# A change to a kernel

A Trainium2 kernel in raw Bass. Each change is traced through the code before it is run; then its result is given, and at the end why.

## The inputs

From the reference program:

~~~python
kernel_name = 'mk_decoder_postln_d1_seqx_r8_ee6d6b'
~~~

The reference program's inputs, by name, type and shape:

~~~text
x: float32 [2, 512, 128]
ctx_1024: float32 [2, 154, 128]
L0_attn_Wq: float32 [128, 128]
L0_attn_Wk: float32 [128, 128]
L0_attn_Wv: float32 [128, 128]
L0_attn_Wf: float32 [128, 16]
L0_attn_Wbet: float32 [128, 16]
L0_attn_Wo: float32 [128, 128]
L0_attn_delta: float32 [16]
L0_attn_lamb_params: float32 [128]
L0_attn_norm_weight: float32 [128]
L0_attn_gate_w1: float32 [128, 8]
L0_attn_gate_w2: float32 [8, 128]
L0_xattn_Wq: float32 [128, 128]
L0_xattn_bq: float32 [128]
L0_xattn_Wk: float32 [128, 128]
L0_xattn_bk: float32 [128]
L0_xattn_Wv: float32 [128, 128]
L0_xattn_bv: float32 [128]
L0_xattn_Wo: float32 [128, 128]
L0_xattn_bo: float32 [128]
L0_ffn_keys: float32 [16, 128]
L0_ffn_w1: float32 [16, 512, 128]
L0_ffn_b1: float32 [16, 512]
L0_ffn_w2: float32 [16, 128, 512]
L0_ffn_b2: float32 [16, 128]
L0_ffn_rw: float32 [16, 128]
L0_ffn_rb: float32 [16]
~~~

## The kernel

This version passes the check below. Parts that the changes do not touch are left out, as marked.

~~~python
from contextlib import ExitStack
import concourse.bass as bass
from concourse import mybir
F32 = mybir.dt.float32
F32R = mybir.dt.float32r
U32 = mybir.dt.uint32
ALU = mybir.AluOpType
ACT = mybir.ActivationFunctionType
AX = mybir.AxisListType
P = 128
B, S, D = 2, 512, 128
H, DH = 16, 8
TB = S // P
G = TB * H
C = 154
CR = C - P
NQ = H // 4
E, F = 16, 512
FC = F // P
TOPK = 4
LAMBDA_LOWER = 0.25
L2_EPS = 1e-6
NORM_EPS = 1e-5
SM_SCALE = DH ** -0.5
LNEXP = "natural_log_exp_and_others"
GELU_SET = "gelu_and_others"
def bc(ap, axis, n):
    v = ap.unsqueeze(axis)
    shape = list(v.shape)
    shape[axis] = n
    return v.broadcast_to(tuple(shape))
def decoder_layer(nc, xTok, xT, ctxT, wqkv, wsmall, gw2, wo, cols, rowsb, xw, keysrw, b2, w1T, w2T, b1T, consts, out):
    ctx = ExitStack()
    with ctx:
        def sb(name, shape, dt=F32):
            return ctx.enter_context(nc.sbuf_tensor(name, shape, dt))
        def sem(name):
            return ctx.enter_context(nc.semaphore(name))
        def f(ap):
            return ap.bitcast(F32)
        PS = ctx.enter_context(nc.psum_tensor("PS", [P, 8, 512], F32))
# ... lines 42 to 76 left out
        KS = sb("KS", [P, B, NQ, 4, C], F32R)
# ... lines 78 to 81 left out
        hid = sb("hid", [P, 2, FC, S])
        sq, qsq, beta, kinv, qtok, kbeta, prod, gateh = (hid[:, i // FC, i % FC, :] for i in range(2 * FC))
        gateh = gateh[0:DH, :]
        fgt = sb("fgt", [P, S])
# ... lines 86 to 91 left out
        M = sb("M", [P, DH, DH + 1, G])
        U = Akk[:].rearrange("p k (j g) -> p k j g", g=G)
# ... lines 94 to 108 left out
        QS = sb("QS", [P, NQ, S], F32R)
# ... lines 110 to 121 left out
        top8 = sb("top8", [P, TB, 8])
        idx8 = sb("idx8", [P, TB, 8], U32)
        idx4 = sb("idx4", [P, TB, TOPK])
        w4 = sb("w4", [P, TB, TOPK])
        wsum = sb("wsum", [P, TB])
        oneh = sb("oneh", [P, TB * TOPK, E])
        gates = sb("gates", [P, B * TB, E])
        gatesT = xsol[0:E, :]
        gslot = sb("gslot", [P, 2, TB])
        w1H = sb("w1H", [P, 2, F], F32R)
        w1L = sb("w1L", [P, 2, F], F32R)
        w1_sb = wrep[:, 0, :, :].rearrange("p j n -> p (j n)").rearrange("p (k n) -> p k n", k=2)
        w2_sb = wrep[:, 1, :, :].rearrange("p j n -> p (j n)").rearrange("p (k c n) -> p k c n", k=2, c=FC)
        b1_sb = sb("b1_sb", [P, 2, FC])
        fin = x_sb
        scratch = Pt[:].rearrange("p r s -> p (r s)")
        kx = scratch[:, 0:NQ * B * C].rearrange("p (q n) -> p q n", q=NQ)
        vx = scratch[:, NQ * B * C:NQ * B * C + 2 * B * D].rearrange("p (k b n) -> p k b n", k=2, b=B)
        kE = scratch[:, 4 * S - E:]
        scratch = Osb[:].rearrange("p q s -> p (q s)")
        kxS = scratch[:, 0:NQ * B * C].bitcast(F32R).rearrange("p (q n) -> p q n", q=NQ)
        ctxR = scratch[:, NQ * B * C:NQ * B * C + B * 4 * 32].rearrange("p (b a n) -> p b a n", b=B, a=4)
        softtmp = scratch[:, 4 * S - D:]
        names = """ld_first ld_attn ld_late kk_free pool_set wrepv_ready w3_ready ctxR_ready lamb_abs lamb_ln lamb_ready wrep_ready
        k_ready q_ready zb_ready zf_ready gh_ready g2_ready ksum_ready ksq_ready kcp_ready ghc_ready beta_ready
        f_ready gate_ready qsq_ready qcp_ready kinv_ready qinv_ready kvec_ready qss_ready qn_ready
        rep_ready rep_used eliminated zeros_ready kk_ready tr_ready m_ready solved qsT_ready okv_ready oT_ready og_ready
        ogsq_ready ogms_ready ogr_ready attn_ready attny_ready stats_ready rstd_ready x1_ready x1T_ready x1T_sb
        xq_ready qh_ready ql_ready ms_ready mx_ready nmx_ready nm_ready mh_ready qm_ready sc_ready p_ready pv_done
        ox_sb xt_ready on_ready onT_ready onT_sb xy_ready x2_ready x2T_ready x2H_ready x2L_ready lg_ready xsq_ready
        w4_diff w4_ready g_ready gT_ready gT_sb acc_in_ready acc_init keysq_ready key_ready kE_sb kx_ready kx_sb
        vx_ready vx_sb rc_ready ks_ready v_ready cE_ready kxS_ready pool_rows factor_row ws_ready gslot_ready
        dve_chain act_chain pool_chain h_ready gelu_ready y_ready acc_done out_done fin_ready"""
        s = {n: sem(n) for n in names.split()}
        ld_w1 = [sem(f"ld_w1_{i}") for i in range(2)]
        ld_w2 = [sem(f"ld_w2_{i}") for i in range(2)]
        ld_b1 = [sem(f"ld_b1_{i}") for i in range(2)]
        wh_ready = [sem(f"wh_ready_{i}") for i in range(2)]
        block = ctx.enter_context(nc.Block())
        N_FIRST, N_ATTN, N_LATE = 5, 12, 6
        FIRST = ["k", "q", "ksum", "zb", "zf", ("rep", 0), ("rep", 1), "gh", ("rep", 2), ("rep", 3), ("rep", 4), "g2",
                 ("rep", 5), ("rep", 6)]
        FRONT = (FIRST + [("rep", 7), ("rep", 8), ("rep", 9), ("tr", 0), ("tr", 1)]
                 + [item for m in range(2, 8) for item in (("rep", m + 8), ("tr", m))],
                 FIRST + [("tr", m) for m in range(4)] + [("rep", n) for n in range(7, DH + 4)]
                 + [("tr", m) for m in range(4, 8)] + [("rep", n) for n in range(DH + 4, 2 * DH)])
        def front_bank(b, item):
            return FRONT[b].index(item) % 4
        def front_read(item, b):
            if isinstance(item, tuple):
                kind, n = item
                return ("rep_used", 16 * b + n + 1) if kind == "rep" else ("m_ready", 8 * b + n + 1)
            return {"q": "qcp_ready", "k": "kcp_ready", "zb": "beta_ready", "zf": "f_ready", "ksum": "kinv_ready",
                    "gh": "ghc_ready", "g2": "gate_ready"}[item], b + 1
        def h_bank(b, n):
            return n % 2 if b == 0 else (0, 1, 6, 7)[n % 4]
        def y_bank(u):
            return 2 + u % 2
        TAIL = dict(solutions=21, head_outputs=22, head_squares=25, attn_projection=27, x1_rows=29,
                    x1_transposes=31, cross_queries=32, score_maxima=33, maxima=41, scores=44, head_rows=47,
                    norm_transposes=48, cross_projection=49, x2_rows=51, x2_transposes=53, logits=54,
                    weigh=55, gate_transposes=58, bias_rows=59)
        GATES_0 = 1
        POOL_ROW, POOL_COLUMNS = 5, 4
        def update_rows(engine, scratch, k, i0, i1, step, halves=(0, 1), signal="pool_rows"):
            ni, nj = i1 - i0, DH + 1 - i0
            upd = scratch[:, 0:ni * nj * G].rearrange("p (i j g) -> p i j g", i=ni, j=nj)
            if 0 in halves:
                step(engine.tensor_tensor(upd, bc(M[:, k, i0:i1, :], 2, nj), bc(U[:, k, i0 - 1:, :], 1, ni), ALU.mult))
            if 1 in halves:
                step(engine.tensor_tensor(M[:, i0:i1, i0:, :], M[:, i0:i1, i0:, :], upd, ALU.subtract), signal)
        @block.sync
        def _(sp):
            for n, (dst, src) in enumerate((
                    (wqkv_sb[:], wqkv), (xT_sb[:, 0], xT[:, 0]), (wsmall_sb[:], wsmall), (cols_sb[:], cols),
                    (const_sb[:, 0:2 * P], consts[:, 0:2 * P]), (gw2_sb[:], gw2), (rows_sb[:, 0:D], rowsb[0]),
                    (ctxT_sb[:], ctxT), (xT_sb[:, 1], xT[:, 1]), (const_sb[:, 2 * P:], consts[:, 2 * P:]),
                    (x_sb[:], xTok), (wo_sb[:], wo))):
                sp.dma_start(dst, src).then_inc(s["ld_first" if n < N_FIRST else "ld_attn"], 16)
            for dst, src in ((rows_sb[:, D:2 * D], rowsb[1]), (rows_sb[:, 2 * D:3 * D], rowsb[2]),
                             (rows_sb[:, 3 * D:], rowsb[3]), (xw_sb, xw), (keysrw_sb, keysrw), (b2_sb, b2)):
                sp.dma_start(dst[:], src).then_inc(s["ld_late"], 16)
            def of(t, e, names):
                return t[e] if isinstance(e, int) else t[bass.ds(e, 1)].rearrange(f"o p {names} -> (o p) {names}")
            def first_weights(k, e, done):
                sp.wait_ge(s["ws_ready"], done)
                sp.dma_start(w1_sb[:, k, :], of(w1T, e, "n")).then_inc(ld_w1[k], 16)
            def second_weights(k, e, done, gelus):
                sp.wait_ge(s["gelu_ready"], gelus)
                sp.dma_start(b1_sb[:, k, :], of(b1T, e, "n")).then_inc(ld_b1[k], 16)
                sp.wait_ge(s["y_ready"], done)
                sp.dma_start(w2_sb[:, k, :, :], of(w2T, e, "c n")).then_inc(ld_w2[k], 16)
            def loop_weights(b, i, k):
                second_weights(k, sp.snap(i * 2 + k), sp.snap(i * 2 + (E * b + k - 1)),
                               sp.snap(i * (2 * FC) + FC * (E * b + k - 1)))
                first_weights(k, sp.snap(i * 2 + (k + 2)), sp.snap(i * 2 + (E * b + k + 1)))
            sp.wait_ge(s["rep_used"], 24)
            for k in range(2):
                sp.dma_start(w1_sb[:, k, :], w1T[k]).then_inc(ld_w1[k], 16)
                sp.dma_start(b1_sb[:, k, :], b1T[k]).then_inc(ld_b1[k], 16)
            for k in range(2):
                first_weights(k, 2 + k, 1 + k)
            sp.wait_ge(s["rep_used"], 32)
            for k in range(2):
                sp.dma_start(w2_sb[:, k, :, :], w2T[k]).then_inc(ld_w2[k], 16)
            with sp.Fori(1, E // 2 - 1) as i:
                for k in range(2):
                    loop_weights(0, i, k)
            for k in range(2):
                second_weights(k, E - 2 + k, E - 3 + k, FC * (E - 3 + k))
                first_weights(k, k, E - 1 + k)
            with sp.Fori(0, E // 2 - 1) as i:
                for k in range(2):
                    loop_weights(1, i, k)
            for k in range(2):
                second_weights(k, E - 2 + k, 2 * E - 3 + k, FC * (2 * E - 3 + k))
            for b in range(B):
                sp.wait_ge(s["fin_ready"], TB * (b + 1))
                sp.dma_start(out[:, b], fin[:, b]).then_inc(s["out_done"], 16)
            sp.wait_ge(s["out_done"], 16 * B)
        @block.tensor
        def _(pe):
            mm = nc.tensor.matmul
            def inc(ins, name):
                ins.then_inc(s[name], 1)
            def keep_warm(bank, n):
                for _ in range(n):
                    mm(PS[:, bank, :], ident, xT_sb[:, 0, :], start=True, stop=True)
            def front(b, item):
                n = FRONT[b].index(item)
                bank = n % 4
                before = FRONT[b][bank:n:4]
                if before:
                    name, value = front_read(before[-1], b)
                    pe.wait_ge(s[name], value)
                elif b:
                    name, value = front_read(FRONT[b - 1][bank::4][-1], b - 1)
                    pe.wait_ge(s[name], value)
                xt = xT_sb[:, b, :]
                o = PS[:, bank, :]
                if item == "q":
                    for t in range(TB):
                        last = mm(o[:, t * P:(t + 1) * P], xt[:, t * P:(t + 1) * P], wq, start=True, stop=True)
                    inc(last, "q_ready")
                elif item == "k":
                    inc(mm(o, wqkv_sb[:, 1, :], xt, start=True, stop=True), "k_ready")
                elif item == "zb":
                    inc(mm(o, wfb[:, 1, :], xt, start=True, stop=True), "zb_ready")
                elif item == "zf":
                    inc(mm(o, wfb[:, 0, :], xt, start=True, stop=True), "zf_ready")
                elif item == "ksum":
                    pe.wait_ge(s["ksq_ready"], b + 1)
                    inc(mm(o, headones, sq, start=True, stop=True), "ksum_ready")
                elif item == "gh":
                    inc(mm(o[0:DH, :], gw1, xt, start=True, stop=True), "gh_ready")
                elif item == "g2":
                    pe.wait_ge(s["ghc_ready"], b + 1)
                    inc(mm(o, gw2_sb[:], gateh, start=True, stop=True), "g2_ready")
                elif item[0] == "rep":
                    kv, j = divmod(item[1], DH)
                    if (b, item) == (0, ("rep", DH)):
                        pe.wait_ge(s["wrepv_ready"], 1)
                    inc(mm(o, wrep[:, kv, j, :], xt, start=True, stop=True), "rep_ready")
                else:
                    half, t = divmod(item[1], TB)
                    pe.wait_ge(s["kk_ready"], DH * b + 4 * (half + 1))
                    for jj in range(4):
                        last = nc.tensor.transpose(o[:, jj * P:(jj + 1) * P],
                                                   Akk[:, 4 * half + jj, t * P:(t + 1) * P], ident)
                    inc(last, "tr_ready")
            def solutions(b):
                pe.wait_ge(s["solved"], b + 1)
                for t in range(TB):
                    last = nc.tensor.transpose(PS[:, 4, t * P:(t + 1) * P], xsol[:, t * P:(t + 1) * P], ident)
                inc(last, "qsT_ready")
            def head_outputs(b, js):
                for j in js:
                    pe.wait_ge(s["okv_ready"], DH * b + j + 1)
                    last = mm(PS[:, 5, :], sel[:, j, :], Akv[:, j, :], start=(j == 0), stop=(j == DH - 1))
                if j == DH - 1:
                    inc(last, "oT_ready")
            def head_squares(b):
                pe.wait_ge(s["ogsq_ready"], b + 1)
                inc(mm(PS[:, 6, :], headones, osq[:], start=True, stop=True), "ogms_ready")
            def attn_projection(b):
                pe.wait_ge(s["attn_ready"], b + 1)
                for t in range(TB):
                    last = mm(PS[:, 7, t * P:(t + 1) * P], attn[:, t * P:(t + 1) * P], wo_sb[:],
                              start=True, stop=True)
                inc(last, "attny_ready")
            def x1_transposes(b):
                pe.wait_ge(s["x1_ready"], TB * (b + 1))
                for t in range(TB):
                    last = nc.tensor.transpose(PS[:, 4, t * P:(t + 1) * P], x1[:, t, :], ident)
                inc(last, "x1T_ready")
            def cross_queries(b):
                pe.wait_ge(s["x1T_sb"], b + 1)
                for qd in (1, 2, 3, 0):
                    inc(mm(PS[0:96, 4 + qd, :], w3[:, 0, qd, :, :].rearrange("p r n -> p (r n)"), x1T[:],
                           start=True, stop=True), "xq_ready")
            def score_maxima(b, ns):
                for n in ns:
                    t, qd = divmod(n, NQ)
                    if n < 2:
                        pe.wait_ge(s["ql_ready"], NQ * (b + 1))
                    else:
                        pe.wait_ge(s["mx_ready"], NQ * TB * b + n - 1)
                    for k in range(2):
                        last = mm(PS[:, 4 + 2 * (n % 2) + k, 0:2 * C], QS[0:96, qd, t * P:(t + 1) * P],
                                  KS[0:96, b, qd, 2 * k:2 * k + 2, :].rearrange("p h c -> p (h c)"),
                                  start=True, stop=True)
                    inc(last, "ms_ready")
            def maxima_transposes(b):
                pe.wait_ge(s["nmx_ready"], b + 1)
                for t in range(TB):
                    last = nc.tensor.transpose(PS[:, 4, t * P:(t + 1) * P], nmx[:, t, :], ident)
                inc(last, "nm_ready")
            def scores(b, i):
                qd, st = divmod(i, 5)
                if i < 2:
                    pe.wait_ge(s["qm_ready"], b + 1)
                else:
                    pe.wait_ge(s["p_ready"], 20 * b + i - 1)
                keys = Kr[:, b, qd, :, :].rearrange("p a n -> p (a n)") if st == 0 else KS[:, b, qd, st - 1, 0:P]
                inc(mm(PS[:, 6 + i % 2, :], keys, QS[:, qd, :], start=True, stop=True), "sc_ready")
            def values(b, i):
# ... lines 348 to 351 left out
                if st == 0:
                    last = mm(PS[:, 4 + qd % 2, :], Vr[:, b, qd, :, :].rearrange("p a n -> p (a n)"),
                              Pt[:, i % 4, :], start=True, stop=False, skip_group_check=True)
                else:
                    a = st - 1
                    last = mm(PS[32 * a:32 * a + 32, 4 + qd % 2, :], Vm[:, b, 4 * qd + a, :], Pt[:, i % 4, :],
                              start=False, stop=True, tile_position=(0, 32 * a), skip_group_check=True)
                inc(last, "pv_done")
            def cross_step(b, i):
                values(b, i)
                if i < 18:
                    scores(b, i + 2)
            def head_rows(b):
                for t in range(TB):
                    pe.wait_ge(s["ox_sb"], NQ * (b + 1))
                    for qd in range(NQ):
                        last = nc.tensor.transpose(PS[:, 4 + t, qd * P:(qd + 1) * P],
                                                   Osb[:, qd, t * P:(t + 1) * P], ident)
                    inc(last, "xt_ready")
            def norm_transposes(b):
                pe.wait_ge(s["on_ready"], b + 1)
                for t in range(TB):
                    last = nc.tensor.transpose(
                        PS[:, 4, t * P:(t + 1) * P],
                        On[:, t * H:(t + 1) * H, :].rearrange("p h k -> p (h k)"), ident)
                inc(last, "onT_ready")
            def cross_projection(b):
                pe.wait_ge(s["onT_sb"], b + 1)
                for t in range(TB):
                    last = mm(PS[:, 5, t * P:(t + 1) * P], OnT[:, t * P:(t + 1) * P], xwo, start=True, stop=True)
                inc(last, "xy_ready")
            def x2_transposes(b):
                pe.wait_ge(s["x2_ready"], TB * (b + 1))
                for t in range(TB):
                    last = nc.tensor.transpose(PS[:, 6, t * P:(t + 1) * P], x2[:, b, t, :], ident)
                inc(last, "x2T_ready")
            def logits(b):
                pe.wait_ge(s["rc_ready"], 1)
                pe.wait_ge(s["x2L_ready"], b + 1)
                for t in range(TB):
                    o, blk = PS[:, 7, t * E:(t + 1) * E], slice(t * P, (t + 1) * P)
                    mm(o, x2H[:, b, blk], rcH[:], start=True, stop=False)
                    mm(o, x2H[:, b, blk], rcL[:], start=False, stop=False)
                    last = mm(o, x2L[:, b, blk], rcH[:], start=False, stop=True)
                inc(last, "lg_ready")
            def gate_transposes(b):
                pe.wait_ge(s["g_ready"], b + 1)
                for t in range(TB):
                    last = nc.tensor.transpose(PS[0:E, 4, t * P:(t + 1) * P], gates[:, b * TB + t, :], ident)
                inc(last, "gT_ready")
            def bias_rows(b):
                pe.wait_ge(s["gT_sb"], b + 1)
                for t in range(TB):
                    last = mm(PS[:, 5, t * P:(t + 1) * P], gatesT[:, t * P:(t + 1) * P], b2_sb[:], start=True, stop=True)
                inc(last, "acc_in_ready")
            def setup():
                pe.wait_ge(s["ld_late"], 16 * N_LATE)
                pe.wait_ge(s["w3_ready"], 1)
                pe.wait_ge(s["keysq_ready"], 1)
                inc(mm(PS[:, 4, 0:E], onesq[:], keysq[:], start=True, stop=True), "key_ready")
                pe.wait_ge(s["ctxR_ready"], 1)
                for b in range(B):
                    mm(PS[:, 5, b * D:(b + 1) * D], ctxT_sb[:, b, 0:P], xwv, start=True, stop=True)
# ... lines 415 to 424 left out
            def up_chunk(b, u, c, r=0):
                k, n = u % 2, FC * u + c
                if c == 0:
                    pe.wait_ge(s["ws_ready"], r + (E * b + u + 1))
                if b == 0 and n >= 2 or b == 1 and n < 2:
                    pe.wait_ge(s["gelu_ready"], FC * E * b + n - 1)
                elif b == 1 and n >= 4:
                    pe.wait_ge(s["gelu_ready"], r * FC + (FC * E * b + n - 3))
                o, blk = PS[:, h_bank(b, n), :], slice(c * P, (c + 1) * P)
                mm(o, w1H[:, k, blk], x2H[:, b, :], start=True, stop=False)
                mm(o, w1H[:, k, blk], x2L[:, b, :], start=False, stop=False)
                inc(mm(o, w1L[:, k, blk], x2H[:, b, :], start=False, stop=True), "h_ready")
            def down_block(b, u, t, r=0):
                if t == 0:
                    pe.wait_ge(ld_w2[u % 2], r * 8 + 16 * ((E * b + u) // 2 + 1))
                    pe.wait_ge(s["gelu_ready"], r * FC + FC * (E * b + u + 1))
                    if E * b + u >= 2:
                        pe.wait_ge(s["acc_done"], r * TB + TB * (E * b + u - 1))
                for c in range(FC):
                    last = mm(PS[:, y_bank(u), t * P:(t + 1) * P], hid[:, u % 2, c, t * P:(t + 1) * P],
                              w2_sb[:, u % 2, c, :], start=(c == 0), stop=(c == FC - 1))
                if t == TB - 1:
                    inc(last, "y_ready")
            pe.wait_ge(s["zeros_ready"], 1)
            for _ in range(3):
                mm(PS[:, 7, :], zeros[:, 0:P], zeros, start=True, stop=True)
            pe.wait_ge(s["ld_first"], 16 * N_FIRST)
            pe.wait_ge(s["wrep_ready"], 1)
            for item in FRONT[0][:5]:
                front(0, item)
            pe.wait_ge(s["wrep_ready"], 2)
            for item in FRONT[0][5:11]:
                front(0, item)
            pe.wait_ge(s["ld_attn"], 16 * (N_ATTN - N_FIRST))
            for item in FRONT[0][11:]:
                front(0, item)
            setup()
            for item in ("k", "q", "ksum", "zb", "zf", "gh", "g2"):
                front(1, item)
            pe.wait_ge(s["eliminated"], 1)
            for n in range(3):
                front(1, ("rep", n))
            solutions(0)
            head_outputs(0, range(DH))
            front(1, ("rep", 3))
            head_squares(0)
            front(1, ("rep", 4))
            front(1, ("rep", 5))
            attn_projection(0)
            front(1, ("rep", 6))
            x1_transposes(0)
            cross_queries(0)
            front(1, ("tr", 0))
            front(1, ("tr", 1))
            pe.wait_ge(s["ks_ready"], 1)
            early = {1: ("tr", 2), 3: ("tr", 3), 6: ("rep", 7), 8: ("rep", 8), 11: ("rep", 9)}
            for n in range(NQ * TB):
                score_maxima(0, (n,))
                if n in early:
                    front(1, early[n])
            maxima_transposes(0)
            front(1, ("rep", 10))
            keep_warm(5, 1)
            pe.wait_ge(s["v_ready"], 1)
# ... lines 489 to 492 left out
            for i in range(20):
                cross_step(0, i)
                if i in early:
                    front(1, early[i])
            head_rows(0)
            norm_transposes(0)
            cross_projection(0)
            front(1, ("rep", 15))
            x2_transposes(0)
            logits(0)
# ... lines 503 to 552 left out
        def _(act):
            A = nc.scalar.activation
            count = {}
            def step(ins, name="act_chain"):
                ins.then_inc(s[name], 1)
                count[name] = count.get(name, 0) + 1
                act.wait_ge(s[name], count[name])
            def copy(dst, src, name):
                step(nc.scalar.copy(dst, src), name)
            def norm_tables(norm):
                nc.scalar.preload_act_table_set(LNEXP)
                norm(1)
            def rsqrt(dst, src, name, scale=1.0, eps=L2_EPS):
                step(A(dst, src, ACT.Ln, bias=epst[:, 0:1] if eps == L2_EPS else epst[:, 1:2], scale=scale))
                step(A(dst, dst, ACT.Exp, scale=-0.5), name)
            def query_norms(b):
                act.wait_ge(s["qss_ready"], b + 1)
                rsqrt(qinv[:], qss[:], "qinv_ready")
            def front(b):
                bank = {x: PS[:, front_bank(b, x), :] for x in FRONT[b]}
                act.wait_ge(s["k_ready"], b + 1)
                step(A(sq, bank["k"], ACT.Square), "ksq_ready")
                if b:
                    act.wait_ge(s["kk_free"], b)
                copy(kbeta, bank["k"], "kcp_ready")
                act.wait_ge(s["q_ready"], b + 1)
                step(A(qsq, bank["q"], ACT.Square), "qsq_ready")
                act.wait_ge(s["ksum_ready"], b + 1)
                rsqrt(kinv, bank["ksum"], "kinv_ready")
                copy(qtok, bank["q"], "qcp_ready")
                if b == 0:
                    query_norms(b)
                act.wait_ge(s["zb_ready"], b + 1)
                step(A(beta, bank["zb"], ACT.Sigmoid), "beta_ready")
                act.wait_ge(s["zf_ready"], b + 1)
                step(A(fgt[:], bank["zf"], ACT.Sigmoid, bias=delta_col), "f_ready")
                act.wait_ge(s["gh_ready"], b + 1)
                copy(gateh, bank["gh"][0:DH, :], "ghc_ready")
                act.wait_ge(s["g2_ready"], b + 1)
                step(A(gateT[:, b, :], bank["g2"], ACT.Sigmoid), "gate_ready")
                nc.scalar.preload_act_table_set(LNEXP)
            def states(b, ms):
                for m in ms:
                    half, t = divmod(m, TB)
                    act.wait_ge(s["tr_ready"], 2 * TB * b + m + 1)
                    copy(M[:, :, 4 * half:4 * half + 4, t * H:(t + 1) * H].rearrange("p i j h -> p j h i"),
                         PS[:, front_bank(b, ("tr", m)), :].rearrange("p (j h i) -> p j h i", j=4, h=H), "m_ready")
            def head_squares(b):
                act.wait_ge(s["og_ready"], b + 1)
                step(A(osq[:], og[:], ACT.Square), "ogsq_ready")
            def head_norms(b):
                act.wait_ge(s["ogms_ready"], b + 1)
                rsqrt(orr[:], PS[:, 6, :], "ogr_ready", scale=1.0 / DH, eps=NORM_EPS)
            def layer_rstd(n):
                act.wait_ge(s["stats_ready"], n)
                rsqrt(rstd[:], mv[:, :, 1], "rstd_ready", eps=NORM_EPS)
            def x1_columns(b):
                act.wait_ge(s["x1T_ready"], b + 1)
                copy(x1T[:], PS[:, 4, :], "x1T_sb")
            def cross_queries(b):
                for n, qd in enumerate((1, 2, 3, 0)):
                    act.wait_ge(s["xq_ready"], NQ * b + n + 1)
                    step(A(QS[0:96, qd, :], PS[0:96, 4 + qd, :], ACT.Identity, bias=cols_sb[0:96, 3 + qd:4 + qd]),
                         "qh_ready")
            def maxima(b):
                act.wait_ge(s["nm_ready"], b + 1)
                act.wait_ge(s["v_ready"], B)
                copy(mh[96:P, :], PS[96:P, 4, :], "mh_ready")
            def exps(b, i):
                act.wait_ge(s["sc_ready"], 20 * b + i + 1)
                if i >= 4:
                    act.wait_ge(s["pv_done"], 20 * b + i - 3)
                step(A(Pt[:, i % 4, :], PS[:, 6 + i % 2, :], ACT.Exp, scale=SM_SCALE), "p_ready")
            def norm_columns(b):
                act.wait_ge(s["onT_ready"], b + 1)
                copy(OnT[:], PS[:, 4, :], "onT_sb")
            def token_squares(b):
                act.wait_ge(s["x2_ready"], TB * (b + 1))
                for t in range(TB):
                    step(A(osq[:, t * P:(t + 1) * P], x2[:, b, t, :], ACT.Square, accum_out=xsq[:, t:t + 1]),
                         "xsq_ready")
            def x2_columns(b):
                act.wait_ge(s["x2T_ready"], b + 1)
                copy(x2H[:, b, :], PS[:, 6, :], "x2H_ready")
            def top_weights(b):
                act.wait_ge(s["w4_diff"], b + 1)
                step(A(w4[:], w4[:], ACT.Exp), "w4_ready")
            def gate_columns(b):
                act.wait_ge(s["gT_ready"], b + 1)
                copy(gatesT, PS[0:E, 4, :], "gT_sb")
            def gelu_chunk(b, u, c, r=0):
                n = FC * u + c
                act.wait_ge(s["h_ready"], r * FC + (FC * E * b + n + 1))
                if c == 0:
                    act.wait_ge(ld_b1[u % 2], r * 8 + 16 * ((E * b + u) // 2 + 1))
                    if E * b + u >= 2:
                        act.wait_ge(s["y_ready"], r + (E * b + u - 1))
                A(hid[:, u % 2, c, :], PS[:, h_bank(b, n), :], ACT.Gelu, bias=b1_sb[:, u % 2, c:c + 1]).then_inc(
                    s["gelu_ready"], 1)
            nc.scalar.preload_act_table_set(LNEXP)
            act.wait_ge(s["pool_set"], 1)
            act.wait_ge(s["ld_first"], 16 * N_FIRST)
            front(0)
            act.wait_ge(s["ld_attn"], 16 * (N_ATTN - N_FIRST))
            step(A(softtmp, lamb_row, ACT.Abs))
            step(A(softtmp, softtmp, ACT.Exp, scale=-1.0))
            step(A(softtmp, softtmp, ACT.Ln, bias=1.0), "lamb_ln")
            act.wait_ge(s["ld_late"], 16 * N_LATE)
            step(A(keysq[:], keysrw_sb[:, 0, :], ACT.Square), "keysq_ready")
            states(0, range(8))
            act.wait_ge(s["key_ready"], 1)
            copy(kE, PS[:, 4, 0:E], "kE_sb")
            act.wait_ge(s["vx_ready"], 1)
            copy(vx.rearrange("p k b n -> p (k b n)"), PS[:, 5, :], "vx_sb")
            for qd in range(NQ):
                act.wait_ge(s["kx_ready"], qd + 1)
                step(A(kx[0:96, qd, :], PS[0:96, 6 + qd % 2, 0:B * C], ACT.Identity,
                       bias=cols_sb[0:96, 3 + NQ + qd:4 + NQ + qd]), "kx_sb")
            front(1)
            act.wait_ge(s["kxS_ready"], 1)
            for b in range(B):
                for qd in range(NQ):
                    for a in range(4):
                        A(KS[:, b, qd, a, :], f(kxS[:, qd, b * C:(b + 1) * C]), ACT.Copy,
                          scale=hmask[:, qd, a:a + 1]).then_inc(s["act_chain"], 1)
                        count["act_chain"] += 1
                act.wait_ge(s["act_chain"], count["act_chain"])
                copy(Kr[:, b, :, :, 0:CR].rearrange("p q a n -> p (q a) n"),
                     f(KS[:, b, :, :, P:C]).rearrange("p q a n -> p (q a) n"), "ks_ready")
            query_norms(1)
            head_squares(0)
            head_norms(0)
# ... lines 685 to 710 left out
                        exps(1, i)
                gelu_chunk(*divmod(u, E), c)
                for part in tail.get(q, ()):
                    part(1)
            norm_tables(lambda b: layer_rstd(5))
            nc.scalar.preload_act_table_set(GELU_SET)
            with act.Fori(0, E - 2, 2) as r:
                for u in (1, 2):
                    for c in range(FC):
                        gelu_chunk(1, u, c, r)
            for c in range(FC):
                gelu_chunk(1, E - 1, c)
            norm_tables(lambda b: layer_rstd(6))
        @block.gpsimd
        def _(pool):
            Gp = nc.gpsimd
            count = {}
            def step(ins, name="pool_chain"):
                ins.then_inc(s[name], 1)
                count[name] = count.get(name, 0) + 1
                pool.wait_ge(s[name], count[name])
            Gp.memset(epst[:, 0:1], L2_EPS)
            step(Gp.memset(epst[:, 1:2], NORM_EPS), "pool_set")
            pool.wait_ge(s["ld_first"], 16 * N_FIRST)
            step(Gp.tensor_copy(wrep[:, 1, :, :].rearrange("p j (h i) -> p j h i", h=H),
                                bc(wqkv_sb[:, 2, :].rearrange("p (h j) -> p j h", h=H), 3, DH)), "wrepv_ready")
            Gp.memset(onesq[:], 1.0)
            Gp.memset(f(Kr[:]), 0.0)
            Gp.memset(Vr[:], 0.0)
            Gp.memset(nmx[:], 0.0)
            Gp.memset(Vm[:], 0.0)
            step(Gp.memset(ctxR, 0.0))
            pool.wait_ge(s["ld_attn"], 16 * (N_ATTN - N_FIRST))
            step(Gp.tensor_copy(ctxR[:, :, :, 0:CR], bc(ctxT_sb[:, :, P:C], 2, 4)), "ctxR_ready")
            pool.wait_ge(s["lamb_ln"], 1)
            step(Gp.tensor_scalar(lamb[:], lamb_row, 0.0, LAMBDA_LOWER, ALU.max, ALU.add))
            step(Gp.tensor_tensor(lamb[:], lamb[:], softtmp, ALU.add), "lamb_ready")
            pool.wait_ge(s["ld_late"], 16 * N_LATE)
            for k in range(2):
                last = Gp.tensor_copy(w3[:, k], bc(xw_sb[:, k, :].rearrange("p (q n) -> p q n", q=NQ), 2, 3))
                if k == 0:
                    step(last)
            step(last, "w3_ready")
            step(Gp.tensor_scalar(rcomb[:], keysrw_sb[:, 0, :], 2.0, None, ALU.mult))
            step(Gp.tensor_tensor(rcomb[:], rcomb[:], keysrw_sb[:, 1, :], ALU.add))
            step(Gp.tensor_copy(rcH[:], rcomb[:]))
            step(Gp.tensor_tensor(rcL[:], rcomb[:], f(rcH[:]), ALU.subtract), "rc_ready")
            pool.wait_ge(s["kE_sb"], 1)
            step(Gp.tensor_tensor(cE[:], rb_row, kE, ALU.subtract), "cE_ready")
            for k in range(POOL_COLUMNS):
                pool.wait_ge(s["factor_row"], k + 1)
                update_rows(Gp, acc[:].rearrange("p b t d -> p (b t d)"), k, POOL_ROW, DH, step)
            pool.wait_ge(s["kx_sb"], NQ)
            step(Gp.tensor_copy(kxS[0:96], kx[0:96]))
            step(Gp.memset(f(kxS[96:P]), 1.0))
            step(Gp.tensor_tensor(kxS[32:64], kx[32:64], f(kxS[32:64]), ALU.subtract), "kxS_ready")
            pool.wait_ge(s["vx_sb"], 1)
            for b in range(B):
                step(Gp.tensor_tensor(Vm[:, b, :, 0:DH], vx[:, 0, b, :].rearrange("p (h k) -> p h k", h=H),
# ... lines 770 to 781 left out
            def split(k, n):
                def chunks(w):
                    return w[:, k, :].rearrange("p (c n) -> p c n", c=FC)
                pool.wait_ge(ld_w1[k], n * 16 + 16)
                Gp.tensor_tensor(chunks(w1H), chunks(w1_sb), bc(onesq[:], 1, FC), ALU.mult).then_inc(wh_ready[k], 1)
                pool.wait_ge(wh_ready[k], n + 1)
                Gp.tensor_tensor(w1L[:, k, :], w1_sb[:, k, :], f(w1H[:, k, :]), ALU.subtract).then_inc(
                    s["ws_ready"], 1)
            for k in range(2):
                split(k, 0)
            with pool.Fori(1, B * E // 2) as n:
                for k in range(2):
                    pool.wait_ge(s["h_ready"], n * (2 * FC) + (FC * (k - 1)))
                    split(k, n)
        @block.vector
        def _(dve):
            V = nc.vector
            count = {}
            def step(ins, name="dve_chain"):
                ins.then_inc(s[name], 1)
                count[name] = count.get(name, 0) + 1
                dve.wait_ge(s[name], count[name])
            def emit(ins, name="dve_chain"):
                ins.then_inc(s[name], 1)
                count[name] = count.get(name, 0) + 1
            def tt(o, a, c, op, name="dve_chain"):
                step(V.tensor_tensor(o, a, c, op), name)
            def flat(ap):
                return ap.rearrange("p t d -> p (t d)")
            def layer_stats(src=res):
                for t in range(TB):
                    (step if t == TB - 1 else emit)(V.bn_stats(stats[:, t, :], src[:, t, :]))
                for t in range(TB):
                    last = V.bn_aggr(mv[:, t, :], stats[:, t, :])
                step(last, "stats_ready")
            def normalise(dst, signal, src=res):
                dve.wait_ge(s["rstd_ready"], count["stats_ready"])
                for t in range(TB):
                    (step if t == TB - 1 else emit)(
                        V.tensor_scalar(dst[:, t, :], src[:, t, :], mv[:, t, 0:1], rstd[:, t:t + 1],
                                        ALU.subtract, ALU.mult), signal)
            def key_vectors(b):
                dve.wait_ge(s["qsq_ready"], b + 1)
                step(V.tensor_reduce(qss[:], qsq.rearrange("p (g i) -> p g i", i=DH), AX.X, ALU.add), "qss_ready")
                dve.wait_ge(s["kcp_ready"], b + 1)
                dve.wait_ge(s["kinv_ready"], b + 1)
                tt(kbeta, kbeta, kinv, ALU.mult)
                dve.wait_ge(s["beta_ready"], b + 1)
                tt(kbeta, kbeta, beta, ALU.mult)
                tt(kc[:], kbeta, kinv, ALU.mult, "kvec_ready")
                dve.wait_ge(s["f_ready"], b + 1)
            def scan(b, n):
                j = n % DH
                dve.wait_ge(s["rep_ready"], 16 * b + n + 1)
                tt(prod, (kc if n < DH else kbeta)[:], PS[:, front_bank(b, ("rep", n)), :], ALU.mult, "rep_used")
                name = "kk_ready" if n < DH else "kk_free" if n == 2 * DH - 1 else "dve_chain"
                step(V.tensor_tensor_scan((Akk if n < DH else Akv)[:, j, :], fgt[:], prod, 0.0,
                                          ALU.mult, ALU.add), name)
            def state(b, m):
                half, t = divmod(m, TB)
                dve.wait_ge(s["tr_ready"], 2 * TB * b + m + 1)
                V.tensor_copy(M[:, :, 4 * half:4 * half + 4, t * H:(t + 1) * H].rearrange("p i j h -> p j h i"),
                              PS[:, front_bank(b, ("tr", m)), :].rearrange("p (j h i) -> p j h i", j=4, h=H)).then_inc(
                                  s["m_ready"], 1)
                dve.wait_ge(s["m_ready"], 2 * TB * b + m + 1)
            def right_sides(b):
                dve.wait_ge(s["qinv_ready"], b + 1)
                dve.wait_ge(s["qcp_ready"], b + 1)
                tt(M[:, :, DH, :].rearrange("p i g -> p g i"), qtok.rearrange("p (g i) -> p g i", i=DH),
                   bc(qinv[:], 2, DH), ALU.mult, "qn_ready")
            def diagonal(b):
                dve.wait_ge(s["m_ready"], 8 * (b + 1))
                dve.wait_ge(s["lamb_ready"], 1)
                Md = M[:].rearrange("p i j g -> p (i j) g")[:, 0:DH * (DH + 1):DH + 2, :].rearrange(
                    "p i (t h) -> p i t h", t=TB)
                tt(Md, Md, bc(lamb[:].rearrange("p (h i) -> p i h", h=H), 2, TB), ALU.add)
            def eliminate(b, k, parts=range(5)):
# ... lines 859 to 861 left out
                if 0 in parts:
                    step(V.reciprocal(rpiv[:], M[:, k, k, :]), "eliminated" if k == DH - 1 else "dve_chain")
                    tt(U[:, k, k:, :], M[:, k, k + 1:, :], bc(rpiv[:], 1, n + 1), ALU.mult,
                       "factor_row" if b == 0 and k < POOL_COLUMNS else "dve_chain")
                end = POOL_ROW if b == 0 and k < POOL_COLUMNS else DH
                cut = k + 1 + ((end - k - 1) // 2 if end - k - 1 >= 4 else end - k - 1)
                for part, i0, i1 in ((1, k + 1, cut), (3, cut, end)):
                    if i1 > i0:
                        update_rows(V, tmp[:], k, i0, i1, step, [p - part for p in parts], "dve_chain")
            def substitute(b):
                y = U[:, :, DH - 1, :]
                for j in range(DH - 1, 0, -1):
                    upd = tmp[:, 0:j * G].rearrange("p (i g) -> p i g", i=j)
                    tt(upd, U[:, 0:j, j - 1, :], bc(y[:, j, :], 1, j), ALU.mult)
                    tt(y[:, 0:j, :], y[:, 0:j, :], upd, ALU.subtract)
                step(V.tensor_copy(xsol[:].rearrange("p (g i) -> p i g", i=DH), y), "solved")
            def outputs(b):
                dve.wait_ge(s["qsT_ready"], b + 1)
                for j in range(DH):
                    emit(V.tensor_tensor(Akv[:, j, :], Akv[:, j, :], PS[:, 4, :], ALU.mult), "okv_ready")
            def gated(b):
                dve.wait_ge(s["oT_ready"], b + 1)
                dve.wait_ge(s["gate_ready"], b + 1)
                tt(og[:], PS[:, 5, :], gateT[:, b, :], ALU.mult, "og_ready")
            def head_normed(b):
                dve.wait_ge(s["ogr_ready"], b + 1)
                step(V.scalar_tensor_tensor(attn[:], og[:], normw_col, orr[:], ALU.mult, ALU.mult), "attn_ready")
            def attn_residual(b):
                dve.wait_ge(s["attny_ready"], b + 1)
                tt(flat(res[:]), flat(x_sb[:, b]), PS[:, 7, :], ALU.add)
                layer_stats()
            def x1_rows(b):
                normalise(x1, "x1_ready")
                tt(x1b, x1, bc(bo_row, 1, TB), ALU.add)
            def cross_queries(b):
                for n, qd in enumerate((1, 2, 3, 0)):
                    dve.wait_ge(s["qh_ready"], NQ * b + n + 1)
                    step(V.scalar_tensor_tensor(QS[64:96, qd, :], PS[64:96, 4 + qd, :], cols_sb[64:96, 3 + qd:4 + qd],
                                                f(QS[64:96, qd, :]), ALU.add, ALU.subtract), "ql_ready")
            def score_maxima(b, ns):
                for n in ns:
# ... lines 903 to 906 left out
                    tile = PS[:, k:k + 2, 0:2 * C].rearrange("p k (h c) -> p k h c", h=2)
                    (step if n == NQ * TB - 1 else emit)(
                        V.tensor_reduce(heads, tile, AX.X, ALU.max, negate=True), "mx_ready")
                if n < NQ * TB - 1:
# ... lines 911 to 913 left out
            def maxima(b):
                dve.wait_ge(s["mh_ready"], b + 1)
                step(V.scalar_tensor_tensor(mh[96:P, :], f(mh[96:P, :]), lowneg_col[96:P], PS[96:P, 4, :],
                                            ALU.mult, ALU.add))
                step(V.tensor_copy(QS[96:P, :, :], bc(f(mh[96:P, :]), 1, NQ)), "qm_ready")
            def head_sums(b, qd):
                dve.wait_ge(s["pv_done"], 20 * b + 5 * (qd + 1))
                step(V.tensor_copy(Osb[:, qd, :], PS[:, 4 + qd % 2, :]), "ox_sb")
            def head_rows(b):
                dve.wait_ge(s["xt_ready"], TB * (b + 1))
                T = PS[:, 4:8, :].rearrange("p t (h w) -> p (t h) w", w=32)
                step(V.reciprocal(rden[:], T[:, :, DH]))
                tt(On, T[:, :, 0:DH], bc(rden[:], 2, DH), ALU.mult, "on_ready")
            def cross_residual(b):
                dve.wait_ge(s["xy_ready"], b + 1)
                tt(flat(res[:]), flat(x1b), PS[:, 5, :], ALU.add)
                layer_stats()
            def x2_rows(b):
                normalise(x2[:, b], "x2_ready")
            def x2_low(b):
                dve.wait_ge(s["x2H_ready"], b + 1)
                tt(x2L[:, b, :], PS[:, 6, :], f(x2H[:, b, :]), ALU.subtract, "x2L_ready")
# ... lines 936 to 943 left out
                tt(w4[:], top8[:, :, 0:TOPK], bc(top8[:, :, 0], 2, TOPK), ALU.subtract, "w4_diff")
                for t in range(TB):
                    step(V.max_index(idx8[:, t, :], top8[:, t, :], logit[:, t, :]))
                step(V.tensor_copy(idx4[:], idx8[:, :, 0:TOPK]))
                tt(oneh[:], bc(iota, 1, TB * TOPK), bc(idx4[:].rearrange("p t r -> p (t r)"), 2, E), ALU.is_equal)
            def weigh(b):
                dve.wait_ge(s["w4_ready"], b + 1)
                step(V.tensor_reduce(wsum[:], w4[:], AX.X, ALU.add))
                step(V.reciprocal(wsum[:], wsum[:]))
                tt(w4[:], w4[:], bc(wsum[:], 2, TOPK), ALU.mult)
                tt(oneh[:], oneh[:], bc(w4[:].rearrange("p t r -> p (t r)"), 2, E), ALU.mult)
                step(V.tensor_reduce(gates[:, b * TB:(b + 1) * TB, :],
                                     oneh[:].rearrange("p (t r) e -> p t e r", t=TB), AX.X, ALU.add), "g_ready")
            def start_sums(b):
                dve.wait_ge(s["acc_in_ready"], b + 1)
                tt(flat(acc[:, b]), flat(x2[:, b]), PS[:, 5, :], ALU.add, "acc_init")
            def accumulate(b, u, gate, r=0):
                dve.wait_ge(s["y_ready"], r + (E * b + u + 1))
                for t in range(TB):
                    V.scalar_tensor_tensor(acc[:, b, t, :], PS[:, y_bank(u), t * P:(t + 1) * P],
                                           gate[:, t:t + 1], acc[:, b, t, :], ALU.mult, ALU.add).then_inc(
                                               s["acc_done"], 1)
            step(V.memset(zeros, 0.0), "zeros_ready")
            dve.wait_ge(s["ld_first"], 16 * N_FIRST)
            step(V.tensor_copy(wfb[:].rearrange("p k (h i) -> p (k h) i", h=H), bc(wsmall_sb[:, 0:2 * H], 2, DH)),
                 "wrep_ready")
            step(V.tensor_copy(wrep[:, 0, :, :].rearrange("p j (h i) -> p j h i", h=H),
                               bc(wqkv_sb[:, 1, :].rearrange("p (h j) -> p j h", h=H), 3, DH)), "wrep_ready")
            key_vectors(0)
            for n in range(DH):
                scan(0, n)
            right_sides(0)
            for n in range(DH, 2 * DH):
                scan(0, n)
            diagonal(0)
            for k in range(DH):
                eliminate(0, k)
            substitute(0)
            outputs(0)
            key_vectors(1)
            scan(1, 0)
            gated(0)
            scan(1, 1)
            scan(1, 2)
            head_normed(0)
            scan(1, 3)
            attn_residual(0)
            x1_rows(0)
            for n in range(4, 7):
                scan(1, n)
            cross_queries(0)
            score_maxima(0, range(NQ * TB))
# ... lines 996 to 1046 left out
            def loop_unit(u, i):
                r = i * 2
                src = gates[:, TB:, :].rearrange("p t (n u) -> p t n u", u=2)[:, :, bass.ds(i, 1), u]
                V.tensor_copy(gslot[:, u, :], src.rearrange("p t o -> p (t o)")).then_inc(s["gslot_ready"], 1)
                dve.wait_ge(s["gslot_ready"], r + (u + 1))
                accumulate(1, u, gslot[:, u, :], r)
                dve.wait_ge(s["acc_done"], r * TB + TB * (E + u + 1))
            def output(b):
                dve.wait_ge(s["acc_done"], TB * E * (b + 1))
                layer_stats(acc[:, b])
                normalise(fin[:, b], "fin_ready", acc[:, b])
# ... lines 1058 to 1062 left out
_OUTS = [((B, S, D), "float32")]
def kernel(**inputs):
# ... lines 1065 to 1068 left out
    def w(name):
        return a["L0_" + name]
    def token_blocks(v):
        return v.reshape(B, TB, P, D).transpose(2, 0, 1, 3)
# ... lines 1073 to 1077 left out
    cols[0:96, 3:3 + NQ] = np.tile(w("xattn_bq").reshape(NQ, 32).T, (3, 1))
    cols[0:96, 3 + NQ:] = np.tile(w("xattn_bk").reshape(NQ, 32).T, (3, 1))
# ... lines 1080 to 1110 left out
    t = {k: nc.dram_tensor(f"in_{k}", v.shape, F32, kind="ExternalInput").ap() for k, v in arrays.items()}
    out = nc.dram_tensor("out", (B, S, D), F32, kind="ExternalOutput").ap()
# ... lines 1113 to 1118 left out
~~~

## The check

Each version is built for the chip and then run in the instruction-level simulator with its race detector on. The run must end, and the outputs must be finite and agree with the reference within bounds. A version can fail by a data race, a semaphore race, a deadlock, NaN or inf, wrong values, a read of memory that it has not written, or a refusal by the build. The simulator fills memory that was never written with NaN and refuses most reads of bytes that still belong to an earlier tile.

## Change 1, to the kernel above

~~~diff
--- before.py
+++ after.py
@@ -142,7 +142,7 @@
         kxS = scratch[:, 0:NQ * B * C].bitcast(F32R).rearrange("p (q n) -> p q n", q=NQ)
         ctxR = scratch[:, NQ * B * C:NQ * B * C + B * 4 * 32].rearrange("p (b a n) -> p b a n", b=B, a=4)
         softtmp = scratch[:, 4 * S - D:]
-        names = """ld_first ld_attn ld_late kk_free pool_set wrepv_ready w3_ready ctxR_ready lamb_abs lamb_ln lamb_ready wrep_ready
+        names = """ld_x ld_first ld_attn ld_late kk_free pool_set wrepv_ready w3_ready ctxR_ready lamb_abs lamb_ln lamb_ready wrep_ready
         k_ready q_ready zb_ready zf_ready gh_ready g2_ready ksum_ready ksq_ready kcp_ready ghc_ready beta_ready
         f_ready gate_ready qsq_ready qcp_ready kinv_ready qinv_ready kvec_ready qss_ready qn_ready
         rep_ready rep_used eliminated zeros_ready kk_ready tr_ready m_ready solved qsT_ready okv_ready oT_ready og_ready
@@ -158,7 +158,7 @@
         ld_b1 = [sem(f"ld_b1_{i}") for i in range(2)]
         wh_ready = [sem(f"wh_ready_{i}") for i in range(2)]
         block = ctx.enter_context(nc.Block())
-        N_FIRST, N_ATTN, N_LATE = 5, 12, 6
+        N_X, N_FIRST, N_ATTN, N_LATE = 2, 5, 12, 6
         FIRST = ["k", "q", "ksum", "zb", "zf", ("rep", 0), ("rep", 1), "gh", ("rep", 2), ("rep", 3), ("rep", 4), "g2",
                  ("rep", 5), ("rep", 6)]
         FRONT = (FIRST + [("rep", 7), ("rep", 8), ("rep", 9), ("tr", 0), ("tr", 1)]
@@ -197,7 +197,7 @@
                     (const_sb[:, 0:2 * P], consts[:, 0:2 * P]), (gw2_sb[:], gw2), (rows_sb[:, 0:D], rowsb[0]),
                     (ctxT_sb[:], ctxT), (xT_sb[:, 1], xT[:, 1]), (const_sb[:, 2 * P:], consts[:, 2 * P:]),
                     (x_sb[:], xTok), (wo_sb[:], wo))):
-                sp.dma_start(dst, src).then_inc(s["ld_first" if n < N_FIRST else "ld_attn"], 16)
+                sp.dma_start(dst, src).then_inc(s["ld_x" if n < N_X else "ld_first" if n < N_FIRST else "ld_attn"], 16)
             for dst, src in ((rows_sb[:, D:2 * D], rowsb[1]), (rows_sb[:, 2 * D:3 * D], rowsb[2]),
                              (rows_sb[:, 3 * D:], rowsb[3]), (xw_sb, xw), (keysrw_sb, keysrw), (b2_sb, b2)):
                 sp.dma_start(dst[:], src).then_inc(s["ld_late"], 16)
@@ -448,9 +448,12 @@
             pe.wait_ge(s["zeros_ready"], 1)
             for _ in range(3):
                 mm(PS[:, 7, :], zeros[:, 0:P], zeros, start=True, stop=True)
-            pe.wait_ge(s["ld_first"], 16 * N_FIRST)
+            pe.wait_ge(s["ld_x"], 16 * N_X)
+            for item in FRONT[0][:2]:
+                front(0, item)
+            pe.wait_ge(s["ld_first"], 16 * (N_FIRST - N_X))
             pe.wait_ge(s["wrep_ready"], 1)
-            for item in FRONT[0][:5]:
+            for item in FRONT[0][2:5]:
                 front(0, item)
             pe.wait_ge(s["wrep_ready"], 2)
             for item in FRONT[0][5:11]:
@@ -574,14 +577,13 @@
                 step(A(sq, bank["k"], ACT.Square), "ksq_ready")
                 if b:
                     act.wait_ge(s["kk_free"], b)
-                copy(kbeta, bank["k"], "kcp_ready")
+                    nc.scalar.copy(kbeta, bank["k"]).then_inc(s["kcp_ready"], 1)
                 act.wait_ge(s["q_ready"], b + 1)
                 step(A(qsq, bank["q"], ACT.Square), "qsq_ready")
                 act.wait_ge(s["ksum_ready"], b + 1)
                 rsqrt(kinv, bank["ksum"], "kinv_ready")
-                copy(qtok, bank["q"], "qcp_ready")
-                if b == 0:
-                    query_norms(b)
+                if b:
+                    nc.scalar.copy(qtok, bank["q"]).then_inc(s["qcp_ready"], 1)
                 act.wait_ge(s["zb_ready"], b + 1)
                 step(A(beta, bank["zb"], ACT.Sigmoid), "beta_ready")
                 act.wait_ge(s["zf_ready"], b + 1)
@@ -651,12 +653,13 @@
                     s["gelu_ready"], 1)
             nc.scalar.preload_act_table_set(LNEXP)
             act.wait_ge(s["pool_set"], 1)
-            act.wait_ge(s["ld_first"], 16 * N_FIRST)
+            act.wait_ge(s["ld_first"], 16 * (N_FIRST - N_X))
             front(0)
             act.wait_ge(s["ld_attn"], 16 * (N_ATTN - N_FIRST))
             step(A(softtmp, lamb_row, ACT.Abs))
             step(A(softtmp, softtmp, ACT.Exp, scale=-1.0))
             step(A(softtmp, softtmp, ACT.Ln, bias=1.0), "lamb_ln")
+            query_norms(0)
             act.wait_ge(s["ld_late"], 16 * N_LATE)
             step(A(keysq[:], keysrw_sb[:, 0, :], ACT.Square), "keysq_ready")
             states(0, range(8))
@@ -731,7 +734,7 @@
                 pool.wait_ge(s[name], count[name])
             Gp.memset(epst[:, 0:1], L2_EPS)
             step(Gp.memset(epst[:, 1:2], NORM_EPS), "pool_set")
-            pool.wait_ge(s["ld_first"], 16 * N_FIRST)
+            pool.wait_ge(s["ld_first"], 16 * (N_FIRST - N_X))
             step(Gp.tensor_copy(wrep[:, 1, :, :].rearrange("p j (h i) -> p j h i", h=H),
                                 bc(wqkv_sb[:, 2, :].rearrange("p (h j) -> p j h", h=H), 3, DH)), "wrepv_ready")
             Gp.memset(onesq[:], 1.0)
@@ -964,11 +967,15 @@
                                            gate[:, t:t + 1], acc[:, b, t, :], ALU.mult, ALU.add).then_inc(
                                                s["acc_done"], 1)
             step(V.memset(zeros, 0.0), "zeros_ready")
-            dve.wait_ge(s["ld_first"], 16 * N_FIRST)
+            dve.wait_ge(s["ld_first"], 16 * (N_FIRST - N_X))
             step(V.tensor_copy(wfb[:].rearrange("p k (h i) -> p (k h) i", h=H), bc(wsmall_sb[:, 0:2 * H], 2, DH)),
                  "wrep_ready")
             step(V.tensor_copy(wrep[:, 0, :, :].rearrange("p j (h i) -> p j h i", h=H),
                                bc(wqkv_sb[:, 1, :].rearrange("p (h j) -> p j h", h=H), 3, DH)), "wrep_ready")
+            dve.wait_ge(s["k_ready"], 1)
+            step(V.tensor_copy(kbeta, PS[:, front_bank(0, "k"), :]), "kcp_ready")
+            dve.wait_ge(s["q_ready"], 1)
+            step(V.tensor_copy(qtok, PS[:, front_bank(0, "q"), :]), "qcp_ready")
             key_vectors(0)
             for n in range(DH):
                 scan(0, n)
~~~

### Trace

1. The hunks in order.
 - `ld_x` joins `names`, and `N_X = 2` appears.
 - The first DMA loop gives n=0 (`wqkv_sb`) and n=1 (`xT_sb[:, 0]`) to `ld_x`, n=2..4 (`wsmall_sb`, `cols_sb`, `const_sb[:, 0:2P]`) to `ld_first`, and the rest to `ld_attn`.
 - PE waits for `ld_x` 32, runs "k" and "q", then waits for `ld_first` 48 and `wrep_ready` 1 and runs items 2..4.
 - ACT `front`: the copies of banks "k" and "q" to `kbeta` and `qtok` remain only for b=1, without a self-wait. `query_norms(0)` moves behind `lamb_ln`.
 - ACT, Pool and DVE each wait for `ld_first` 48 instead of 80.
 - DVE gains two `tensor_copy` from PSUM into `kbeta` and `qtok` before `key_vectors(0)`, signalling `kcp_ready` and `qcp_ready`.

2. Semaphore totals. `ld_x` receives 2*16 = 32 and PE asks 16*2 = 32. `ld_first` receives 3*16 = 48 and all waiters ask 48. `ld_attn` still receives 7*16 = 112. Every wait is for the full total, so no partial count is met by other increments.

3. Who now waits for `wqkv_sb`? PE does, through `ld_x`. DVE reads `bc(wqkv_sb[:, 1, :]...)` for `wrep[:, 0]` after only `ld_first` 48, and Pool reads `wqkv_sb[:, 2, :]` for `wrepv_ready` after only `ld_first` 48. Neither engine has waited on `ld_x`, and neither has waited on a PE signal by then: DVE's first PE wait, `k_ready`, comes after the copy, and Pool has waited only for its own `pool_set`. The only link is that all five DMAs are issued by SP. The Trainium skill's DMA page says completion is not FIFO per issuing engine. It also says each semaphore write is strongly ordered behind earlier writes of its own SDMA engine, so a later DMA on k=16 engines would cover an earlier one. Whether all three later loads take k=16 hangs on array shapes; 128 partitions on both sides would give it. The chip may thus order this in practice, but neither engine waits on `ld_x` itself. This is a likely data race in a detector that follows semaphores, and is not certain from this step alone.

4. The other readers of the two `ld_x` buffers. PE's `xt` and `wqkv_sb[:, 1, :]` follow `ld_x`. `wq` has its definition in left-out lines. The "ksum" matmul uses `headones`, also defined there; it follows `ld_first` 48, as `zb` and `zf` do with `wrep_ready` 1. PE is covered.

5. Banks for b=0: `front_bank` is index % 4. "k" is 0, "q" 1, "ksum" 2, "zb" 3, "zf" 0 again (index 4), ("rep",0) 1 again (index 5), ("rep",1) 2, "gh" 3, ("rep",2) 0. Bank 0 at "zf": `before[-1]` is "k", so PE waits for `kcp_ready` 1. That signal now comes from DVE's copy and no longer implies that ACT's `A(sq, bank["k"], ACT.Square)` has finished. Is that Square ordered before "zf"? PE executed "ksum" first with `pe.wait_ge(s["ksq_ready"], b + 1)`, and `ksq_ready` is the Square's own completion. Bank 0 is closed by that line.

6. Bank 1 at ("rep", 0): `before[-1]` is "q", and `front_read` gives `qcp_ready` 1. In the old code ACT ran `step(A(qsq, bank["q"], ACT.Square), "qsq_ready")`, waited for it, and later copied `bank["q"]`, so `qcp_ready` covered both reads. Now DVE increments `qcp_ready` after `dve.wait_ge(s["q_ready"], 1)` and its copy. Does DVE wait for `qsq_ready` before this? No: that wait is the first line of `key_vectors(0)`, after the increment.
 Does PE learn of the Square another way? Its waits up to this matmul are `zeros_ready`, `ld_x`, `ld_first`, `wrep_ready` 1, `ksq_ready` 1, `kcp_ready` 1, `wrep_ready` 2 and `qcp_ready` 1. The only ACT signal there is `ksq_ready`, which ACT raises before it starts the q Square. So nothing orders ACT's read of PS bank 1 before PE's write of the `("rep", 0)` result to bank 1, on all quadrants. If the Square lags, `qsq` takes rep products. This is an unordered PSUM read and write.

7. Could timing hide it? DVE does the 1024-element `wrep` copy first, then `kbeta`, then `qtok`, while ACT does two 512-element Squares. The Square may well finish first, yet that is luck of durations; no wait enforces it.

8. Two readers in one bank. ACT's Square of bank 0 and DVE's `tensor_copy(kbeta, PS[:, 0, :])` both depend only on `k_ready`; likewise bank 1 with `q_ready`. The Trainium skill's PSUM page counts read against read by ScalarE and VectorE in one bank and quadrant as a collision. A second conflict of the same kind, possible depending on time.

9. Later items on b=0. ("rep",1) on bank 2 waits for `kinv_ready`, from ACT after the q Square; it comes after ("rep",0), too late to help it. Bank 3 "gh" waits for `beta_ready`, fine.

10. b=1. ACT waits for `kk_free` 1, then copies `kbeta` with a plain increment to `kcp_ready` 2. The `kk_free` increment follows DVE's first increment, so the order between the two incrementing engines holds. `qcp_ready` 2 follows in the same way. Both Squares have completed by their `step` before their bank's copy, so PE's waits for 2 cover all reads. Dropping the self-wait leaves no ACT instruction reading `kbeta` or `qtok`; DVE waits for both semaphores.

11. Hang check. `query_norms(0)` needs `qss_ready` 1 from DVE, whose `key_vectors(0)` needs `qsq_ready`, `kinv_ready`, `beta_ready` and `f_ready`, all raised in ACT `front(0)`. DVE's `right_sides(0)` needs `qinv_ready` 1, which needs `ld_attn` and ACT's finish of `front(0)`. "gh" and "g2" on PE wait for ACT and ("rep",3) and earlier scans below `DH`, which DVE does before `right_sides`. No cycle.

12. Legality: fp32 `tensor_copy` from PSUM to SBUF with one PSUM input is allowed, and shapes are [P, 512]. No space growth.

13. Weighing. The run should terminate and values may even come out right by timing. The firm fault is step 6: `qcp_ready` no longer covers ACT's q Square before PE rewrites bank 1. The unwaited `wqkv_sb` reads of step 3 are met earlier in time but lean on how DMA order is modelled. Both, and step 8, belong to the same class. The forecast is a data race.

Verdict before the run: it fails with a data race (chance of passing: 6 in 100).

### Result

The version failed with a data race.

~~~text
PsumBankConflict: PSUM bank conflict (core 0): Activation READ(PS) and the earlier DVE READ(PS) both use PSUM bank 0, partitions 0-31, and nothing orders them: the earlier instruction is DVE instruction #4 and engine Activation is only synchronized with DVE instructions through #1.
Prior Instruction I-2512 : DVE TensorCopy wait:S[k_ready]>=1 out=[dt.float32@hid_set+2560:[[4096, 128], [1, 512]]] in=[dt.float32@PS_set:[[4096, 128], [1, 512]]]  update:S[kcp_ready]++1
Current Instruction I-1680 : ACT Activation wait:S[k_ready]>=1 out=[dt.float32@hid_set:[[4096, 128], [1, 512]]] in=[dt.float32@PS_set:[[4096, 128], [1, 512]], 0, 1, 0] func=ActivationFunctionType.Square  update:S[ksq_ready]++1
~~~

## Trying a fix

Step 8 found it: ACT's `ksq_ready` Square I-1680 and DVE's `kbeta` copy I-2512 (DVE #4) share bank 0, while ACT knows DVE only through #1. Waiting for `ksq_ready` and `qsq_ready` orders both banks and closes step 6; `ld_x` waits close step 3.

~~~diff
--- before.py
+++ after.py
@@ -735,4 +735,5 @@
             Gp.memset(epst[:, 0:1], L2_EPS)
             step(Gp.memset(epst[:, 1:2], NORM_EPS), "pool_set")
+            pool.wait_ge(s["ld_x"], 16 * N_X)
             pool.wait_ge(s["ld_first"], 16 * (N_FIRST - N_X))
             step(Gp.tensor_copy(wrep[:, 1, :, :].rearrange("p j (h i) -> p j h i", h=H),
@@ -968,4 +969,5 @@
                                                s["acc_done"], 1)
             step(V.memset(zeros, 0.0), "zeros_ready")
+            dve.wait_ge(s["ld_x"], 16 * N_X)
             dve.wait_ge(s["ld_first"], 16 * (N_FIRST - N_X))
             step(V.tensor_copy(wfb[:].rearrange("p k (h i) -> p (k h) i", h=H), bc(wsmall_sb[:, 0:2 * H], 2, DH)),
@@ -974,6 +976,8 @@
                                bc(wqkv_sb[:, 1, :].rearrange("p (h j) -> p j h", h=H), 3, DH)), "wrep_ready")
             dve.wait_ge(s["k_ready"], 1)
+            dve.wait_ge(s["ksq_ready"], 1)
             step(V.tensor_copy(kbeta, PS[:, front_bank(0, "k"), :]), "kcp_ready")
             dve.wait_ge(s["q_ready"], 1)
+            dve.wait_ge(s["qsq_ready"], 1)
             step(V.tensor_copy(qtok, PS[:, front_bank(0, "q"), :]), "qcp_ready")
             key_vectors(0)
~~~

Each DVE copy now follows ACT's Square of its bank, so `kcp_ready` and `qcp_ready` again cover both readers before PE rewrites banks 0 and 1. ACT raises both Square signals without needing DVE's copies, so no cycle arises. The `ld_x` waits ask the full 32. Counts and space stay the same. The remaining risk lies in left-out readers and the two-engine increments, which `kk_free` orders. Chance of passing: 89 in 100.

The patched version passed the check.

The run confirms that the four added waits together pass; the patched version was not run on a chip. No run tested the `ld_x` waits alone. The patch cures the reported fault and gives up the overlap of each bank's Square with its DVE copy. DVE's `ld_x` wait also holds the `wfb` copy, which reads `wsmall_sb` only; that wait could stand just before the `wrep` copy. The new split of the loads stays.

## Why change 1 failed

Two engines may not read one PSUM bank in the same quadrant unordered. The message reports this, and the Trainium skill's PSUM page agrees: a ScalarE read against a VectorE read raises `PSUM_COLLISION`, and colliding readers mostly get wrong data. A chip is harmed whenever the two reads overlap; that was not run. Before the change ACT did both reads itself, in order and with self-waits.

The trace in hindsight. The forecast was right. Step 8 names the reported pair, but ranks it "second" and "possible depending on time"; the message says nothing orders the reads, and only a chip's actual overlap is a matter of timing. Step 13 instead calls step 6 "the firm fault". That gap is real in the printed code, but the message does not report it, and the patched version lacks it because DVE waits for `qsq_ready` first.

Step 3's "This is a likely data race in a detector that follows semaphores" is not what the message reports, and the patched version puts both reads of `wqkv_sb` behind `ld_x` 32. Step 4 rests on left-out definitions for `wq` and `headones`. Step 11 overstates the scans that PE needs before "g2": "gh" (index 7) comes before any wait on a scan, and up to "g2" (index 11) PE waits only for `rep_used` 1 and 2, through ("rep", 3) and ("rep", 4); its finding of no cycle stands.

To carry over. When a PSUM read moves from one engine to another, list every access by another engine to that bank in the same quadrants and find the wait that orders each pair, reads against reads included. Then check that the signal which frees the bank for PE still covers the readers left on the old engine.
